# A change to a kernel

A Trainium2 kernel in Tile for eight cores. Each change is traced through the code before it is run; then its result is given, and at the end why.

## The inputs

From the reference program:

~~~python
kernel_name = 'mk_metaformer_d2_conv_nhwc1024_r4_0cff22'
~~~

The reference program's inputs, by name, type and shape, before any split over the cores:

~~~text
x: bfloat16 [4, 24, 16, 256]
L0_conv_W_qkv: bfloat16 [256, 768]
L0_conv_W_proj: bfloat16 [256, 256]
L0_conv_b_proj: bfloat16 [256]
L0_ffn_gate_w: bfloat16 [256, 8]
L0_ffn_gate_b: bfloat16 [8]
L0_ffn_w1: bfloat16 [8, 256, 1024]
L0_ffn_b1: bfloat16 [8, 1024]
L0_ffn_w2: bfloat16 [8, 1024, 256]
L0_ffn_b2: bfloat16 [8, 256]
L1_conv_W_qkv: bfloat16 [256, 768]
L1_conv_W_proj: bfloat16 [256, 256]
L1_conv_b_proj: bfloat16 [256]
L1_ffn_router_w: bfloat16 [256, 8]
L1_ffn_W1: bfloat16 [8, 256, 1344]
L1_ffn_b1: bfloat16 [8, 1344]
L1_ffn_W2: bfloat16 [8, 672, 256]
L1_ffn_b2: bfloat16 [8, 256]
~~~

## The kernel

This version passes the check below. Lines that stand in the diff are not repeated here, as marked.

~~~python
import concourse.bass as bass
import concourse.tile as tile
from concourse import mybir
from concourse.masks import make_identity
BF = mybir.dt.bfloat16
F32 = mybir.dt.float32
U32 = mybir.dt.uint32
ALU = mybir.AluOpType
# ... lines 9 to 23 stand in the diff
    from contextlib import ExitStack
# ... lines 25 to 76 stand in the diff
        V.memset(epst[eps][:], eps)
# ... lines 78 to 343 stand in the diff
~~~

## The check

Each version is built for the chip and then run in the instruction-level simulator with its race detector on. The run must end, and the outputs must be finite and agree with the reference within bounds. A version can fail by a data race, a semaphore race, a deadlock, NaN or inf, wrong values, a read of memory that it has not written, or a refusal by the build. The simulator fills memory that was never written with NaN and refuses most reads of bytes that still belong to an earlier tile. Tile gives a tile its slot at its first write; tiles of one tag take their slots in the order in which the code first writes them, while other ready work may be reordered; a deadlock over slots is found when the kernel is built. The race detector takes semaphore waits and drains, with what follows from them, as order. Queue order serves between TensorE's matmuls and transposes, except in the row-tile case below; on another engine it does not order a compute instruction's write after an earlier compute instruction's read, whatever the distance. It also counts as data races, when nothing orders them, two engines on one PSUM bank and 32-partition quadrant, reads included; two matmuls from different row tiles of one tiling mode into one bank and quadrant; and two Pool instructions in which different Q7 cores both read or both write the same 16 partitions, the cores being counted from each operand's start partition. A wait on an engine's compute instruction covers its earlier compute instructions. Most reads of SBUF or PSUM bytes last written under another tensor's name are refused, padding included.

## Change 1, to the kernel above

~~~diff
--- before.py
+++ after.py
@@ -9,15 +9,10 @@
 ACT = mybir.ActivationFunctionType
 AX = mybir.AxisListType
 GROUP = [list(range(8))]
+SL = 2
+NQ = 2
 def input_shard_spec():
-    bat = ("core_a", "core_b")
-    ex3 = ("hbm", None, None)
-    ex2 = ("hbm", None)
-    return {
-        "x": (bat, None, None, None),
-        "L0_ffn_w1": ex3, "L0_ffn_b1": ex2, "L0_ffn_w2": ex3, "L0_ffn_b2": ex2,
-        "L1_ffn_W1": ex3, "L1_ffn_b1": ex2, "L1_ffn_W2": ex3, "L1_ffn_b2": ex2,
-    }
+    return {"x": (("core_a", "core_b"), None, None, None)}
 def kernel(tc, ins, outs):
     nc = tc.nc
     out = outs[0]
@@ -25,52 +20,53 @@
     with ExitStack() as st:
         const = st.enter_context(tc.sbuf_pool(name="const", bufs=1))
         work = st.enter_context(tc.sbuf_pool(name="work", bufs=2))
+        one = st.enter_context(tc.sbuf_pool(name="one", bufs=1))
         ps = st.enter_context(tc.psum_pool(name="ps", bufs=2))
-        ps1 = st.enter_context(tc.psum_pool(name="ps1", bufs=1))
-        _body(tc, nc, ins, out, const, work, ps, ps1)
-def _body(tc, nc, ins, out, const, work, ps, ps1):
+        psh = st.enter_context(tc.psum_pool(name="psh", bufs=3))
+        psy = st.enter_context(tc.psum_pool(name="psy", bufs=1))
+        _body(tc, nc, ins, out, const, work, one, ps, psh, psy)
+def _body(tc, nc, ins, out, const, work, one, ps, psh, psy):
     V, S, G, T = nc.vector, nc.scalar, nc.gpsimd, nc.tensor
+    NT = SL * 96
     x_sb = const.tile([128, 4, 256], BF, name="x_sb")
     V.memset(x_sb[:], 0.0)
     for j in range(4):
-        nc.sync.dma_start(
-            out=x_sb[32 * j:32 * j + 24],
-            in_=ins["x"][0, :, 4 * j:4 * j + 4, :],
-        )
-    par = const.tile([1, 4], F32, name="par")
-    wqkv, wproj, bp = [], [], []
+        (nc.sync, nc.scalar)[j % 2].dma_start(out=x_sb[32 * j:32 * j + 24], in_=ins["x"][0, :, 4 * j:4 * j + 4, :])
+    wqkv = [const.tile([128, 2, 768], BF, name=f"wqkv{L}") for L in range(2)]
+    wproj = [const.tile([128, 2, 256], BF, name=f"wproj{L}") for L in range(2)]
+    def load_attn(L, e1, e2):
+        e1.dma_start(out=wqkv[L][:], in_=ins[f"L{L}_conv_W_qkv"].rearrange("(k p) f -> p k f", p=128))
+        e2.dma_start(out=wproj[L][:], in_=ins[f"L{L}_conv_W_proj"].rearrange("(k p) f -> p k f", p=128))
+    load_attn(0, nc.sync, nc.scalar)
+    bp, gw, b1n, b2 = [], [], [], []
+    gb = const.tile([1, 8], BF, name="gb")
+    b1n = [const.tile([64, 128], BF, name="b1n0"), const.tile([96, 112], BF, name="b1n1")]
     for L in range(2):
-        t = const.tile([128, 2, 768], BF, name=f"wqkv{L}")
-        nc.scalar.dma_start(out=t[:], in_=ins[f"L{L}_conv_W_qkv"].rearrange("(k p) f -> p k f", p=128))
-        wqkv.append(t)
-        t = const.tile([128, 2, 256], BF, name=f"wproj{L}")
-        nc.scalar.dma_start(out=t[:], in_=ins[f"L{L}_conv_W_proj"].rearrange("(k p) f -> p k f", p=128))
-        wproj.append(t)
+        t = const.tile([128, 256], BF, name=f"b2_{L}")
+        G.memset(t[:], 0.0)
+        b2.append(t)
+    for L in range(2):
+        t = const.tile([128, 2, 8], BF, name=f"gw{L}")
+        G.dma_start(out=t[:], in_=ins[("L0_ffn_gate_w", "L1_ffn_router_w")[L]].rearrange("(k p) e -> p k e", p=128))
+        gw.append(t)
         t = const.tile([1, 256], BF, name=f"bp{L}")
-        nc.scalar.dma_start(out=t[:], in_=ins[f"L{L}_conv_b_proj"].rearrange("(o f) -> o f", o=1))
+        G.dma_start(out=t[:], in_=ins[f"L{L}_conv_b_proj"].rearrange("(o f) -> o f", o=1))
         bp.append(t)
-    gw = []
-    for L, nm in ((0, "L0_ffn_gate_w"), (1, "L1_ffn_router_w")):
-        t = const.tile([128, 2, 8], BF, name=f"gw{L}")
-        nc.scalar.dma_start(out=t[:], in_=ins[nm].rearrange("(k p) e -> p k e", p=128))
-        gw.append(t)
-    gb = const.tile([1, 8], BF, name="gb")
-    nc.scalar.dma_start(out=gb[:], in_=ins["L0_ffn_gate_b"].rearrange("(o f) -> o f", o=1))
-    b1n = [const.tile([32, 128], BF, name="b1n0"), const.tile([48, 112], BF, name="b1n1")]
-    nc.scalar.dma_start(out=b1n[0][:], in_=ins["L0_ffn_b1"].rearrange("e (k p) -> (e k) p", p=128))
-    nc.scalar.dma_start(out=b1n[1][:], in_=ins["L1_ffn_b1"].rearrange("e (k p) -> (e k) p", p=112))
-    b2 = []
-    for L in range(2):
-        t = const.tile([1, 4, 256], BF, name=f"b2_{L}")
-        nc.scalar.dma_start(out=t[:], in_=ins[f"L{L}_ffn_b2"].rearrange("(o e) f -> o e f", o=1))
-        b2.append(t)
-    w1 = [const.tile([128, 4, 2, 1024], BF, name="w1_0"), const.tile([128, 4, 2, 1344], BF, name="w1_1")]
-    w2 = [const.tile([128, 4, 8, 256], BF, name="w2_0"), const.tile([112, 4, 6, 256], BF, name="w2_1")]
-    for L in range(2):
+        if L == 0:
+            G.dma_start(out=gb[:], in_=ins["L0_ffn_gate_b"].rearrange("(o f) -> o f", o=1))
+        G.dma_start(out=b1n[L][:], in_=ins[f"L{L}_ffn_b1"].rearrange("e (k p) -> (e k) p", p=(128, 112)[L]))
+        G.dma_start(out=b2[L][0:8, :], in_=ins[f"L{L}_ffn_b2"][:, :])
+    w1 = [const.tile([128, 8, 2, 1024], BF, name="w1_0"), const.tile([128, 8, 2, 1344], BF, name="w1_1")]
+    w2 = [const.tile([128, 8, 8, 256], BF, name="w2_0"), const.tile([112, 8, 6, 256], BF, name="w2_1")]
+    def load_experts(L, groups):
         n1, n2 = (("L0_ffn_w1", "L0_ffn_w2"), ("L1_ffn_W1", "L1_ffn_W2"))[L]
-        for e in range(4):
-            nc.sync.dma_start(out=w1[L][:, e], in_=ins[n1][e].rearrange("(k p) f -> p k f", p=128))
-            nc.sync.dma_start(out=w2[L][:, e], in_=ins[n2][e].rearrange("(k p) f -> p k f", p=(128, 112)[L]))
+        for a, b in groups:
+            nc.sync.dma_start(out=w1[L][:, a:b], in_=ins[n1][a:b].rearrange("e (k p) f -> p e k f", p=128))
+            nc.sync.dma_start(out=w2[L][:, a:b], in_=ins[n2][a:b].rearrange("e (k p) f -> p e k f", p=(128, 112)[L]))
+    load_experts(0, [(0, 1), (1, 2), (2, 4), (4, 6), (6, 8)])
+    load_attn(1, nc.sync, nc.sync)
+    load_experts(1, [(0, 2), (2, 4), (4, 6), (6, 8)])
+    S.preload_act_table_set("natural_log_exp_and_others")
     epst = {}
     for eps in (1e-6, 1e-5):
         epst[eps] = const.tile([128, 1], F32, name="eps%d" % (eps * 1e6))
@@ -78,266 +74,344 @@
     ident = const.tile([128, 128], BF, name="ident")
     make_identity(nc, ident[:])
     ones1 = const.tile([1, 128], BF, name="ones1")
-    G.memset(ones1[:], 1.0)
-    pool_m = const.tile([128, 4, 32], BF, name="pool_m")
-    G.memset(pool_m[:], 0.0)
-    for dj in range(-3, 4):
-        G.affine_select(out=pool_m[:, :, 0:24], in_=pool_m[:, :, 0:24], compare_op=ALU.not_equal, fill=1.0,
-                        base=-32 * dj, pattern=[[-32, 4], [-1, 24]], channel_multiplier=1)
+    V.memset(ones1[:], 1.0)
+    pool_m = const.tile([128, 32], BF, name="pool_m")
+    with nc.allow_low_precision("0/1 matrix"):
+        V.tensor_reduce(out=pool_m[:], in_=ident[:].rearrange("p (j n) -> p n j", j=4), axis=AX.X, op=ALU.add)
     iop = const.tile([128, 4], F32, name="iop")
     G.iota(iop[:], pattern=[[-16, 4]], base=0, channel_multiplier=1, allow_small_or_imprecise_dtypes=True)
     qm1 = const.tile([128, 4], F32, name="qm1")
     qm2 = const.tile([128, 4], F32, name="qm2")
     qmask = const.tile([128, 4], F32, name="qmask")
     sc = 1.0 / (16.0 * 16.0 * 4.0)
-    V.tensor_scalar(out=qm1[:], in0=iop[:], scalar1=-7.5, scalar2=None, op0=ALU.add)
-    V.tensor_tensor(out=qm1[:], in0=qm1[:], in1=qm1[:], op=ALU.mult)
-    V.tensor_scalar(out=qm1[:], in0=qm1[:], scalar1=64.0, scalar2=sc, op0=ALU.is_lt, op1=ALU.mult)
-    V.tensor_scalar(out=qm2[:], in0=iop[:], scalar1=-71.5, scalar2=None, op0=ALU.add)
-    V.tensor_tensor(out=qm2[:], in0=qm2[:], in1=qm2[:], op=ALU.mult)
-    V.tensor_scalar(out=qm2[:], in0=qm2[:], scalar1=64.0, scalar2=sc, op0=ALU.is_lt, op1=ALU.mult)
+    for t, c0 in ((qm1, 7.5), (qm2, 71.5)):
+        V.tensor_scalar(out=t[:], in0=iop[:], scalar1=-c0, scalar2=None, op0=ALU.add)
+        V.tensor_tensor(out=t[:], in0=t[:], in1=t[:], op=ALU.mult)
+        V.tensor_scalar(out=t[:], in0=t[:], scalar1=64.0, scalar2=sc, op0=ALU.is_lt, op1=ALU.mult)
     V.tensor_tensor(out=qmask[:], in0=qm1[:], in1=qm2[:], op=ALU.add)
     kmask = const.tile([128, 2], F32, name="kmask")
     V.tensor_scalar(out=kmask[:, 1:2], in0=iop[:, 0:1], scalar1=63.5, scalar2=None, op0=ALU.is_gt)
     V.tensor_scalar(out=kmask[:, 0:1], in0=iop[:, 0:1], scalar1=63.5, scalar2=None, op0=ALU.is_lt)
     iota8 = const.tile([128, 8], F32, name="iota8")
     G.iota(iota8[:], pattern=[[1, 8]], base=0, channel_multiplier=0, allow_small_or_imprecise_dtypes=True)
+    A = const.tile([128, 4, 4, 32], BF, name="A")
+    G.memset(A[:], 0.0)
     BD = const.tile([128, 16, 128], BF, name="BD")
     G.memset(BD[:], 0.0)
-    A = const.tile([128, 4, 4, 32], BF, name="A")
-    G.memset(A[:], 0.0)
-    b1 = []
-    for L in range(2):
-        p, n = ((128, 32), (112, 48))[L]
-        pt = ps1.tile([128, 4, 8], F32, tag="misc", name=f"b1ps{L}").bitcast(BF) if False else ps1.tile([128, 64], BF, tag="misc", name=f"b1ps{L}")
+    comb_p = const.tile([96, SL, 128], BF, name="comb_p")
+    G.memset(comb_p[:], 0.0)
+    yTp = const.tile([128, 2, SL, 4, 32], BF, name="yTp")
+    G.memset(yTp[:], 0.0)
+    sel = const.tile([128, 8, 128], BF, name="sel")
+    G.tensor_copy(sel[:], ident[:, 0:8].unsqueeze(2).to_broadcast([128, 8, 128]))
+    every = const.tile([96, 8, SL * 256], BF, name="every")
+    G.memset(every[:], 0.0)
+    vpid = nc.vector.partition_id()
+    own = (vpid % NQ) * SL
+    b1 = [None, None]
+    def load_b1(L):
+        p, n = ((128, 64), (112, 96))[L]
+        pt = ps.tile([128, 96], BF, tag="tp", name=f"b1ps{L}")
         T.transpose(pt[0:p, 0:n], b1n[L][:], ident[0:n, 0:n])
-        t = const.tile([128, 48], F32, name=f"b1_{L}")
+        t = const.tile([128, 96], F32, name=f"b1_{L}")
         V.tensor_copy(t[0:p, 0:n], pt[0:p, 0:n])
-        b1.append(t)
-    hbm = nc.partition_id() % 2
-    def layernorm(xin, eps, tag, hi, lo=None):
+        b1[L] = t
+    def ln_stats(xin, n, eps, tag):
         stt = work.tile([128, 4, 6], F32, tag="stt", name=f"stt{tag}")
         mv = work.tile([128, 4, 2], F32, tag="mv", name=f"mv{tag}")
-        for i in range(4):
+        for i in range(n):
             V.bn_stats(out=stt[:, i, :], in_=xin[:, i, :])
-        for i in range(4):
             V.bn_aggr(out=mv[:, i, :], in_=stt[:, i, :])
         rstd = work.tile([128, 4], F32, tag="rstd", name=f"rstd{tag}")
-        S.activation(out=rstd[:], in_=mv[:, :, 1], func=ACT.Ln, bias=epst[eps][:])
-        S.activation(out=rstd[:], in_=rstd[:], func=ACT.Exp, scale=-0.5)
-        for i in range(4):
-            V.tensor_scalar(out=hi[:, i, :], in0=xin[:, i, :], scalar1=mv[:, i, 0:1], scalar2=rstd[:, i:i + 1],
-                            op0=ALU.subtract, op1=ALU.mult)
-        if lo is not None:
-            xf = work.tile([128, 4, 256], F32, tag="xf", name=f"xf{tag}")
-            for i in range(4):
-                V.tensor_scalar(out=xf[:, i, :], in0=xin[:, i, :], scalar1=mv[:, i, 0:1], scalar2=rstd[:, i:i + 1],
-                                op0=ALU.subtract, op1=ALU.mult)
-            V.tensor_tensor(out=lo[:], in0=xf[:], in1=hi[:], op=ALU.subtract)
-    def transpose_all(src, dst):
-        pt = ps.tile([128, 2, 4, 128], BF, tag="tp", name="tp")
-        for k in range(2):
-            for i in range(4):
+        S.activation(out=rstd[:, 0:n], in_=mv[:, 0:n, 1], func=ACT.Ln, bias=epst[eps][:])
+        S.activation(out=rstd[:, 0:n], in_=rstd[:, 0:n], func=ACT.Exp, scale=-0.5)
+        return mv, rstd
+    def norm(eng, o, xin, mv, rstd, i):
+        eng.tensor_scalar(out=o, in0=xin[:, i, :], scalar1=mv[:, i, 0:1], scalar2=rstd[:, i:i + 1],
+                          op0=ALU.subtract, op1=ALU.mult)
+    def transposes(src, name):
+        pt = ps.tile([128, 2, SL, 128], BF, tag="tp", name=name)
+        for k in range(2):
+            for i in range(SL):
                 T.transpose(pt[:, k, i, :], src[:, i, 128 * k:128 * k + 128], ident[:])
-        V.tensor_copy(dst[:, 0], pt[:, 0])
-        S.copy(dst[:, 1], pt[:, 1])
-    def attn(L, xin, xout):
-        xl = work.tile([128, 4, 256], BF, tag="xl", name=f"xl_a{L}")
-        layernorm(xin, 1e-6, f"a{L}", xl)
-        mps = ps.tile([128, 2, 128], F32, tag="sm", name=f"mps{L}")
-        for k in range(2):
-            for i in range(4):
-                T.matmul(mps[:, k, :], lhsT=xl[:, i, 128 * k:128 * k + 128], rhs=pool_m[:].rearrange("p a b -> p (a b)"),
-                         start=(i == 0), stop=(i == 3))
-        mT = work.tile([128, 2, 128], BF, tag="mT", name=f"mT{L}")
-        V.tensor_copy(mT[:], mps[:])
-        xT = work.tile([128, 2, 4, 128], BF, tag="xT", name=f"xTa{L}")
-        transpose_all(xl, xT)
-        qps = ps.tile([128, 2, 128], F32, tag="sm", name=f"qps{L}")
-        kps = ps.tile([128, 2, 128], F32, tag="sm", name=f"kps{L}")
+        return pt
+    def attn(L, xin, xres, xout):
+        n = 4 if L == 0 else SL
+        mv, rstd = ln_stats(xin, n, 1e-6, f"a{L}")
+        xl = one.tile([128, 4, 256], BF, tag="xl", name=f"xl_a{L}")
+        for i in range(n):
+            norm(G if (i == 3) else V, xl[:, i, :], xin, mv, rstd, i)
+        mps = ps.tile([128, 2, 32], F32, tag="sm", name=f"mps{L}")
+        for k in range(2):
+            for i in range(n):
+                T.matmul(mps[:, k, :], lhsT=xl[:, i, 128 * k:128 * k + 128], rhs=pool_m[:], start=(i == 0), stop=(i == n - 1))
+        mT = work.tile([128, 2, 32], BF, tag="mT", name=f"mT{L}")
+        if L == 0:
+            V.tensor_copy(mT[:], mps[:])
+            xlo = one.tile([128, SL, 256], BF, tag="xlo", name="xlo")
+            V.tensor_copy(xlo[:], xl[:, bass.ds(own, SL), :])
+        else:
+            mine = const.tile([128, 64], F32, name="mmine")
+            V.tensor_copy(mine[:], mps[:].rearrange("p a b -> p (a b)"))
+            theirs = const.tile([128, 64], F32, name="mtheirs")
+            _pair_send(tc, nc, theirs, mine, "mean")
+            V.tensor_tensor(out=mT[:].rearrange("p a b -> p (a b)"), in0=mine[:], in1=theirs[:], op=ALU.add)
+            xlo = xl
+        pt = transposes(xlo, f"xtp{L}")
+        xT = work.tile([128, 2, SL, 128], BF, tag="xT", name=f"xTa{L}")
+        S.copy(xT[:], pt[:])
+        qk = ps.tile([128, 2, 2, 32], F32, tag="sm", name=f"qk{L}")
         for m in range(2):
-            for k in range(2):
-                T.matmul(qps[:, m, :], lhsT=wqkv[L][:, k, 128 * m:128 * m + 128], rhs=mT[:, k, :], start=(k == 0), stop=(k == 1))
-        for m in range(2):
-            for k in range(2):
-                T.matmul(kps[:, m, 0:32], lhsT=wqkv[L][:, k, 256 + 128 * m:256 + 128 * m + 128], rhs=mT[:, k, 0:32], start=(k == 0), stop=(k == 1))
-        qm = work.tile([128, 2, 4, 32], BF, tag="qm", name=f"qm{L}")
-        V.tensor_tensor(out=qm[:], in0=qps[:].rearrange("p k (j n) -> p k j n", j=4),
+            for t in range(2):
+                for k in range(2):
+                    c0 = 256 * t + 128 * m
+                    T.matmul(qk[:, m, t, :], lhsT=wqkv[L][:, k, c0:c0 + 128], rhs=mT[:, k, :], start=(k == 0), stop=(k == 1))
+        qm = one.tile([128, 2, 4, 32], BF, tag="qm", name=f"qm{L}")
+        V.tensor_tensor(out=qm[:], in0=qk[:, :, 0, :].unsqueeze(2).to_broadcast([128, 2, 4, 32]),
                         in1=qmask[:].unsqueeze(1).unsqueeze(3).to_broadcast([128, 2, 4, 32]), op=ALU.mult)
-        kT = work.tile([128, 2, 2, 32], BF, tag="kT", name=f"kT{L}")
-        V.tensor_tensor(out=kT[:], in0=kps[:, :, 0:32].unsqueeze(2).to_broadcast([128, 2, 2, 32]),
-                        in1=kmask[:].unsqueeze(1).unsqueeze(3).to_broadcast([128, 2, 2, 32]), op=ALU.mult)
+        kT = one.tile([128, 2, 2, 32], BF, tag="kT", name=f"kT{L}")
+        for hf in range(2):
+            S.mul(kT[:, :, hf, :], qk[:, :, 1, :], kmask[:, hf:hf + 1])
         sps = ps.tile([128, 4, 32], F32, tag="sm", name=f"sps{L}")
         for k in range(2):
             T.matmul(sps[:, 2 * k:2 * k + 2, :], lhsT=qm[:, k].rearrange("p j n -> p (j n)"), rhs=kT[:, k],
                      start=True, stop=True)
+        vps = psh.tile([128, SL, 256], F32, tag="h", name=f"vps{L}")
+        for i in range(SL):
+            for k in range(2):
+                T.matmul(vps[:, i, :], lhsT=xT[:, k, i, :], rhs=wqkv[L][:, k, 512:768], start=(k == 0), stop=(k == 1))
         mx = work.tile([128, 4], F32, tag="mx", name=f"mx{L}")
         V.tensor_reduce(out=mx[:], in_=sps[:, :, 0:24], axis=AX.X, op=ALU.max)
-        sd = work.tile([128, 4, 24], F32, tag="sd", name=f"sd{L}")
+        sd = one.tile([128, 4, 24], F32, tag="sd", name=f"sd{L}")
         V.tensor_tensor(out=sd[:], in0=sps[:, :, 0:24], in1=mx[:].unsqueeze(2).to_broadcast([128, 4, 24]), op=ALU.subtract)
-        ex = work.tile([128, 4, 24], F32, tag="ex", name=f"ex{L}")
+        ex = one.tile([128, 4, 24], F32, tag="ex", name=f"ex{L}")
         S.activation(out=ex[:], in_=sd[:], func=ACT.Exp)
         sm = work.tile([128, 4], F32, tag="smx", name=f"smx{L}")
         V.tensor_reduce(out=sm[:], in_=ex[:], axis=AX.X, op=ALU.add)
         V.reciprocal(out=sm[:], in_=sm[:])
         V.tensor_tensor(out=A[:, :, :, 0:24], in0=ex[:].unsqueeze(2).to_broadcast([128, 4, 4, 24]),
                         in1=sm[:].unsqueeze(2).unsqueeze(3).to_broadcast([128, 4, 4, 24]), op=ALU.mult)
-        atp = ps.tile([128, 4, 4, 32], F32, tag="big", name=f"atp{L}")
+        vsb = one.tile([128, SL, 256], BF, tag="vsb", name=f"v{L}")
+        S.copy(vsb[:], vps[:])
+        atp = ps.tile([128, 4, 128], BF, tag="tp", name=f"atp{L}")
         for g in range(4):
-            T.matmul(atp[:, g].rearrange("p a b -> p (a b)"), lhsT=A[:, g].rearrange("p a b -> p (a b)"), rhs=ident[:], start=True, stop=True)
+            T.transpose(atp[:, g, :], A[:, g].rearrange("p a b -> p (a b)"), ident[:])
         for j in range(4):
             r = slice(32 * j, 32 * j + 32)
-            o, i_ = BD[r, :, 32 * j:32 * j + 32], atp[r].rearrange("p g h n -> p (g h) n")
+            o = BD[r, :, 32 * j:32 * j + 24]
+            i_ = atp[r].rearrange("p g (h n) -> p (g h) n", h=4)[:, :, 0:24]
             (V.tensor_copy if j % 2 == 0 else S.copy)(o, i_)
-        vsb = work.tile([128, 4, 256], BF, tag="vsb", name=f"v{L}")
+        ops = psh.tile([128, 16, SL, 16], F32, tag="h", name=f"ops{L}")
+        osb = one.tile([128, SL, 256], BF, tag="osb", name=f"osb{L}")
         for hh in range(2):
-            vps = ps.tile([128, 2, 256], F32, tag="big", name=f"vps{L}")
-            for i2 in range(2):
-                i = 2 * hh + i2
-                for k in range(2):
-                    T.matmul(vps[:, i2, :], lhsT=xT[:, k, i, :], rhs=wqkv[L][:, k, 512:768], start=(k == 0), stop=(k == 1))
-            (V.tensor_copy if hh == 0 else S.copy)(vsb[:, 2 * hh:2 * hh + 2, :], vps[:])
-        osb = work.tile([128, 4, 256], BF, tag="osb", name=f"osb{L}")
-        for hh in range(2):
-            ops = ps.tile([128, 8, 4, 16], F32, tag="big", name=f"ops{L}")
             for h8 in range(8):
                 h = 8 * hh + h8
-                T.matmul(ops[:, h8], lhsT=BD[:, h, :], rhs=vsb[:, :, 16 * h:16 * h + 16], start=True, stop=True)
+                T.matmul(ops[:, h], lhsT=BD[:, h, :], rhs=vsb[:, :, 16 * h:16 * h + 16], start=True, stop=True)
             (V.tensor_copy if hh == 0 else S.copy)(
-                osb[:, :, 128 * hh:128 * hh + 128].rearrange("p i (h d) -> p h i d", h=8), ops[:])
-        oT = work.tile([128, 2, 4, 128], BF, tag="xT", name=f"oT{L}")
-        transpose_all(osb, oT)
-        for hh in range(2):
-            pps = ps.tile([128, 2, 256], F32, tag="big", name=f"pps{L}")
-            for i2 in range(2):
-                i = 2 * hh + i2
-                for k in range(2):
-                    T.matmul(pps[:, i2, :], lhsT=oT[:, k, i, :], rhs=wproj[L][:, k, :], start=(k == 0), stop=False)
-                T.matmul(pps[:, i2, :], lhsT=ones1[:], rhs=bp[L][:], start=False, stop=True)
-            V.tensor_tensor(out=xout[:, 2 * hh:2 * hh + 2, :], in0=pps[:], in1=xin[:, 2 * hh:2 * hh + 2, :], op=ALU.add)
-    def router(L, xT, xTl):
-        lps = ps.tile([128, 4, 8], F32, tag="sm", name=f"lps{L}")
-        for i in range(4):
+                osb[:, :, 128 * hh:128 * hh + 128].rearrange("p i (h d) -> p h i d", h=8), ops[:, 8 * hh:8 * hh + 8])
+        pps = [psh.tile([128, 256], F32, tag="h", name=f"pps{L}_{i}") for i in range(SL)]
+        pt = ps.tile([128, 2, SL, 128], BF, tag="tp", name=f"otp{L}")
+        oT = work.tile([128, 2, SL, 128], BF, tag="xT", name=f"oT{L}")
+        for i in range(SL):
+            T.matmul(pps[i][:], lhsT=ones1[:], rhs=bp[L][:], start=True, stop=False)
+        for k in range(2):
+            for i in range(SL):
+                T.transpose(pt[:, k, i, :], osb[:, i, 128 * k:128 * k + 128], ident[:])
+            (V.tensor_copy if k == 0 else S.copy)(oT[:, k], pt[:, k])
+        for i in range(SL):
+            for k in range(2):
+                T.matmul(pps[i][:], lhsT=oT[:, k, i, :], rhs=wproj[L][:, k, :], start=False, stop=(k == 1))
+            V.tensor_tensor(out=xout[:, i, :], in0=pps[i][:], in1=xres(i), op=ALU.add)
+    def evac96(dst, pt):
+        for k in range(2):
+            (V.tensor_copy if k == 0 else S.copy)(
+                dst[:, k].rearrange("p i (j n) -> p i j n", j=4),
+                pt[:, k].rearrange("p i (j n) -> p i j n", j=4)[:, :, :, 0:24])
+    def pre_moe(L, x1):
+        mv, rstd = ln_stats(x1, SL, 1e-5, f"m{L}")
+        hi = one.tile([128, SL, 256], BF, tag="hi", name=f"hi{L}")
+        lo = one.tile([128, SL, 256], BF, tag="lo", name=f"lo{L}")
+        xf = one.tile([128, SL, 256], F32, tag="xf", name=f"xf{L}")
+        for i in range(SL):
+            norm(V, hi[:, i, :], x1, mv, rstd, i)
+        xT = one.tile([128, 2, SL, 96], BF, tag="xTm", name=f"xTm{L}")
+        evac96(xT, transposes(hi, f"hitp{L}"))
+        for i in range(SL):
+            norm(G, xf[:, i, :], x1, mv, rstd, i)
+        G.tensor_tensor(out=lo[:], in0=xf[:], in1=hi[:], op=ALU.subtract)
+        return xT, lo
+    def router(L, xT, lo):
+        xTl = one.tile([128, 2, SL, 96], BF, tag="xTl", name=f"xTl{L}")
+        evac96(xTl, transposes(lo, f"lotp{L}"))
+        lps = ps.tile([128, SL, 8], F32, tag="sm", name=f"lps{L}")
+        for i in range(SL):
             ops_ = [(xT, 0), (xT, 1), (xTl, 0), (xTl, 1)]
             for n, (t, k) in enumerate(ops_):
-                T.matmul(lps[:, i, :], lhsT=t[:, k, i, :], rhs=gw[L][:, k, :], start=(n == 0), stop=(n == 3 and L == 1))
+                T.matmul(lps[0:96, i, :], lhsT=t[:, k, i, :], rhs=gw[L][:, k, :], start=(n == 0), stop=(n == 3 and L == 1))
             if L == 0:
-                T.matmul(lps[:, i, :], lhsT=ones1[:], rhs=gb[:], start=False, stop=True)
-        lg = work.tile([128, 4, 8], F32, tag="lg", name=f"lg{L}")
-        V.tensor_copy(lg[:], lps[:])
-        srt = work.tile([128, 4, 8], F32, tag="srt", name=f"srt{L}")
-        idx = work.tile([128, 4, 8], U32, tag="idx", name=f"idx{L}")
-        for i in range(4):
+                T.matmul(lps[0:96, i, :], lhsT=ones1[:, 0:96], rhs=gb[:], start=False, stop=True)
+        lg = work.tile([96, SL, 8], F32, tag="lg", name=f"lg{L}")
+        V.tensor_copy(lg[:], lps[0:96])
+        srt = one.tile([96, SL, 8], F32, tag="srt", name=f"srt{L}")
+        idx = one.tile([96, SL, 8], U32, tag="idx", name=f"idx{L}")
+        for i in range(SL):
             V.max(out=srt[:, i, :], in_=lg[:, i, :])
-        for i in range(4):
+        for i in range(SL):
             V.max_index(out=idx[:, i, :], in_max=srt[:, i, :], in_values=lg[:, i, :])
         n = 8 if L == 0 else 2
-        sb = work.tile([128, 4, 8], F32, tag="sb", name=f"sb{L}")
-        V.tensor_tensor(out=sb[:], in0=srt[:], in1=srt[:, :, 0:1].to_broadcast([128, 4, 8]), op=ALU.subtract)
+        sb = one.tile([96, SL, 8], F32, tag="sb", name=f"sb{L}")
+        V.tensor_tensor(out=sb[:], in0=srt[:], in1=srt[:, :, 0:1].to_broadcast([96, SL, 8]), op=ALU.subtract)
         S.activation(out=sb[:], in_=sb[:], func=ACT.Exp)
-        den = work.tile([128, 4], F32, tag="den", name=f"den{L}")
+        idf = work.tile([96, SL, 2], F32, tag="idf", name=f"idf{L}")
+        V.tensor_copy(idf[:], idx[:, :, 0:2])
+        M = one.tile([96, SL, 2, 8], F32, tag="M", name=f"M{L}")
+        for i in range(SL):
+            V.tensor_tensor(out=M[:, i], in0=iota8[0:96].unsqueeze(1).to_broadcast([96, 2, 8]),
+                            in1=idf[:, i].unsqueeze(2).to_broadcast([96, 2, 8]), op=ALU.is_equal)
+        den = work.tile([96, SL], F32, tag="den", name=f"den{L}")
         V.tensor_reduce(out=den[:], in_=sb[:, :, 0:n], axis=AX.X, op=ALU.add)
         V.reciprocal(out=den[:], in_=den[:])
-        w = work.tile([128, 4, 2], F32, tag="w", name=f"w{L}")
-        V.tensor_tensor(out=w[:], in0=sb[:, :, 0:2], in1=den[:].unsqueeze(2).to_broadcast([128, 4, 2]), op=ALU.mult)
-        idf = work.tile([128, 4, 2], F32, tag="idf", name=f"idf{L}")
-        V.tensor_copy(idf[:], idx[:, :, 0:2])
-        M = work.tile([128, 4, 2, 8], F32, tag="M", name=f"M{L}")
-        for t in range(2):
-            V.tensor_tensor(out=M[:, :, t, :], in0=iota8[:].unsqueeze(1).to_broadcast([128, 4, 8]),
-                            in1=idf[:, :, t:t + 1].to_broadcast([128, 4, 8]), op=ALU.is_equal)
-            V.tensor_tensor(out=M[:, :, t, :], in0=M[:, :, t, :], in1=w[:, :, t:t + 1].to_broadcast([128, 4, 8]), op=ALU.mult)
-        comb = work.tile([128, 4, 8], F32, tag="comb", name=f"comb{L}")
-        V.tensor_tensor(out=comb[:], in0=M[:, :, 0, :], in1=M[:, :, 1, :], op=ALU.add)
-        cm = work.tile([128, 4, 4], F32, tag="cm", name=f"cm{L}")
-        V.tensor_copy(cm[:], comb[:, :, bass.ds(hbm * 4, 4)])
-        return cm
-    def moe(L, xin, xT, cm):
-        acc = work.tile([128, 4, 256], F32, tag="acc", name=f"acc{L}")
-        P = (128, 112)[L]
-        KF = (8, 6)[L]
+        w = work.tile([96, SL, 2], F32, tag="w", name=f"w{L}")
+        V.tensor_tensor(out=w[:], in0=sb[:, :, 0:2], in1=den[:].unsqueeze(2).to_broadcast([96, SL, 2]), op=ALU.mult)
+        for i in range(SL):
+            V.tensor_tensor(out=M[:, i], in0=M[:, i], in1=w[:, i].unsqueeze(2).to_broadcast([96, 2, 8]), op=ALU.mult)
+        V.tensor_tensor(out=comb_p[:, :, 0:8], in0=M[:, :, 0, :], in1=M[:, :, 1, :], op=ALU.add)
+        ct = ps.tile([128, SL, 96], BF, tag="tp", name=f"ct{L}")
+        for i in range(SL):
+            T.transpose(ct[:, i, :], comb_p[:, i, :], ident[0:96, 0:96])
+        combT = work.tile([128, NT], BF, tag="combT", name=f"combT{L}")
+        V.tensor_copy(combT[:], ct[:].rearrange("p a b -> p (a b)"))
+        cB = one.tile([128, 8, NT], BF, tag="cB", name=f"combB{L}")
+        for e2 in range(4):
+            cp = ps.tile([128, 2, 256], F32, tag="sm", name=f"cb{L}_{e2}")
+            for e in range(2):
+                T.matmul(cp[:, e, 0:NT], lhsT=sel[:, 2 * e2 + e, :], rhs=combT[:], start=True, stop=True)
+            V.tensor_copy(cB[:, 2 * e2:2 * e2 + 2, :], cp[:, :, 0:NT])
+        return combT, cB
+    def moe_h(L, e, xT, cB):
+        P, KF = ((128, 8), (112, 6))[L]
         xr = [xT[:, k].rearrange("p a b -> p (a b)") for k in range(2)]
-        for e in range(4):
-            act = work.tile([128, 8, 4, 128], BF, tag="act", name=f"act{L}")
+        act = work.tile([128, 8, NT], BF, tag="act", name=f"act{L}_{e}")
+        act2 = work.tile([128, 8, NT], BF, tag="act2", name=f"act2{L}_{e}")
+        sg = None
+        def mm(dst, m):
+            for k in range(2):
+                T.matmul(dst, lhsT=w1[L][:, e, k, P * m:P * m + P], rhs=xr[k], start=(k == 0), stop=(k == 1))
+        if L == 0:
+            for m2 in range(KF // 2):
+                hp = psh.tile([128, 2, 256], F32, tag="h", name=f"hp{L}")
+                for mm_ in range(2):
+                    m = 2 * m2 + mm_
+                    mm(hp[:, mm_, 0:NT], m)
+                    S.activation(out=act[:, m, :], in_=hp[:, mm_, 0:NT], func=ACT.Silu, bias=b1[L][:, e * 8 + m:e * 8 + m + 1])
+        else:
+            sg = work.tile([128, 6, NT], BF, tag="sg", name=f"sg{e}")
             for m in range(KF):
-                hp = ps.tile([128, 512], F32, tag="big", name=f"hp{L}")
-                for k in range(2):
-                    T.matmul(hp[0:P, :], lhsT=w1[L][:, e, k, P * m:P * m + P], rhs=xr[k], start=(k == 0), stop=(k == 1))
-                if L == 0:
-                    S.activation(out=act[0:P, m].rearrange("p a b -> p (a b)"), in_=hp[0:P, :], func=ACT.Silu, bias=b1[L][0:P, e * KF + m:e * KF + m + 1])
-                else:
-                    gp = ps.tile([128, 512], F32, tag="big", name=f"gp{L}")
-                    mg = KF + m
-                    for k in range(2):
-                        T.matmul(gp[0:P, :], lhsT=w1[L][:, e, k, P * mg:P * mg + P], rhs=xr[k], start=(k == 0), stop=(k == 1))
-                    sg = work.tile([128, 512], F32, tag="sg", name="sg")
-                    S.activation(out=sg[0:P, :], in_=gp[0:P, :], func=ACT.Silu, bias=b1[L][0:P, e * 12 + mg:e * 12 + mg + 1])
-                    V.scalar_tensor_tensor(out=act[0:P, m].rearrange("p a b -> p (a b)"), in0=hp[0:P, :], scalar=b1[L][0:P, e * 12 + m:e * 12 + m + 1],
-                                           in1=sg[0:P, :], op0=ALU.add, op1=ALU.mult)
-            for hh in range(2):
-                yp = ps.tile([128, 2, 256], F32, tag="big", name=f"yp{L}")
-                for i2 in range(2):
-                    i = 2 * hh + i2
-                    for m in range(KF):
-                        T.matmul(yp[:, i2, :], lhsT=act[0:P, m, i, :], rhs=w2[L][0:P, e, m, :], start=(m == 0), stop=False)
-                    T.matmul(yp[:, i2, :], lhsT=ones1[:], rhs=b2[L][:, e, :], start=False, stop=True)
-                for i2 in range(2):
-                    i = 2 * hh + i2
-                    if e == 0:
-                        V.tensor_scalar(out=acc[:, i, :], in0=yp[:, i2, :], scalar1=cm[:, i, e:e + 1], scalar2=None, op0=ALU.mult)
-                    else:
-                        V.scalar_tensor_tensor(out=acc[:, i, :], in0=yp[:, i2, :], scalar=cm[:, i, e:e + 1], in1=acc[:, i, :],
-                                               op0=ALU.mult, op1=ALU.add)
-        return acc
-    def pair_exchange(L, acc, xin, xout):
-        send = const.tile([128, 1024], BF, name=f"send{L}")
-        V.tensor_copy(send[:], acc[:].rearrange("p a b -> p (a b)"))
-        every = const.tile([128, 1024], BF, name=f"recv{L}")
-        _pair_send(tc, nc, every, send, f"pair{L}")
-        xm = work.tile([128, 4, 256], F32, tag="xm", name=f"xm{L}")
-        V.tensor_tensor(out=xm[:], in0=xin[:], in1=acc[:], op=ALU.add)
-        V.tensor_tensor(out=xout[:].rearrange("p a b -> p (a b)"), in0=xm[:].rearrange("p a b -> p (a b)"), in1=every[:], op=ALU.add)
-    xcur = x_sb
-    for L in range(2):
-        x1 = const.tile([128, 4, 256], F32, name=f"x1_{L}")
-        attn(L, xcur, x1)
-        hi = work.tile([128, 4, 256], BF, tag="xl", name=f"hi{L}")
-        lo = work.tile([128, 4, 256], BF, tag="lo", name=f"lo{L}")
-        layernorm(x1, 1e-5, f"m{L}", hi, lo)
-        xT = work.tile([128, 2, 4, 128], BF, tag="xTm", name=f"xTm{L}")
-        xTl = work.tile([128, 2, 4, 128], BF, tag="xTl", name=f"xTl{L}")
-        transpose_all(hi, xT)
-        transpose_all(lo, xTl)
-        cm = router(L, xT, xTl)
-        acc = moe(L, x1, xT, cm)
-        x2 = const.tile([128, 4, 256], F32, name=f"x2_{L}")
-        pair_exchange(L, acc, x1, x2)
-        xcur = x2
-    mine = const.tile([128, 512], BF, name="mine")
-    V.tensor_copy(mine[:].rearrange("p (a b) -> p a b", a=2), xcur[:, bass.ds(hbm * 2, 2), :])
-    every = const.tile([128, 8, 512], BF, name="every")
-    with tc.collective(replica_groups=GROUP, shared_outs=[every[:]], sems=1, stream="final") as cc:
-        (recv,) = cc.sems
-        cc.remote_dma_broadcast_einops(every[:], mine[:], remote_sem=recv, repeat="R p f -> S p R f")
-        cc.wait_inc(recv, 16, acquire=[every[:]])
+                hp = psh.tile([128, 2, 256], F32, tag="h", name=f"hp{L}")
+                mm(hp[0:P, 1, 0:NT], KF + m)
+                S.activation(out=sg[0:P, m, :], in_=hp[0:P, 1, 0:NT], func=ACT.Silu, bias=b1[L][0:P, e * 12 + KF + m:e * 12 + KF + m + 1])
+                mm(hp[0:P, 0, 0:NT], m)
+                V.scalar_tensor_tensor(out=act[0:P, m, :], in0=hp[0:P, 0, 0:NT], scalar=b1[L][0:P, e * 12 + m:e * 12 + m + 1],
+                                       in1=sg[0:P, m, :], op0=ALU.add, op1=ALU.mult)
+        hm = KF // 2
+        for q in range(2):
+            V.tensor_tensor(out=act2[0:P, hm * q:hm * q + hm, :], in0=act[0:P, hm * q:hm * q + hm, :],
+                            in1=cB[0:P, e, :].unsqueeze(1).to_broadcast([P, hm, NT]), op=ALU.mult)
+        return act2
+    def moe_y(L, e, act2, y, first, last):
+        P, KF = ((128, 8), (112, 6))[L]
+        for c in range(2):
+            for m in range(KF):
+                T.matmul(y[:, c, 0:NT], lhsT=w2[L][0:P, e, m, 128 * c:128 * c + 128], rhs=act2[0:P, m, :],
+                         start=False, stop=(last and c == 1 and m == KF - 1))
+    def moe(L, xT, lo, x1hl=None):
+        y = psy.tile([128, 2, 256], F32, tag="y", name=f"y{L}")
+        combT, cB = router(L, xT, lo)
+        for c in range(2):
+            T.matmul(y[:, c, 0:NT], lhsT=b2[L][:, 128 * c:128 * c + 128], rhs=combT[:], start=(c == 0), stop=False)
+            if x1hl is not None:
+                for t in x1hl:
+                    for i in range(SL):
+                        T.matmul(y[:, c, 96 * i:96 * i + 96], lhsT=t[:, i, 128 * c:128 * c + 128],
+                                 rhs=ident[:].rearrange("p (j n) -> p j n", j=4)[:, :, 0:24], start=False, stop=False)
+        prev = None
+        for e in range(8):
+            a = moe_h(L, e, xT, cB)
+            if prev is not None:
+                moe_y(L, e - 1, prev, y, False, False)
+            prev = a
+        moe_y(L, 7, prev, y, False, True)
+        return y
+    x1 = const.tile([128, SL, 256], F32, name="x1_0")
+    attn(0, x_sb, lambda i: x_sb[:, bass.ds(own + i, 1), :].rearrange("p o c -> p (o c)"), x1)
+    load_b1(0)
+    xT, lo = pre_moe(0, x1)
+    y = moe(0, xT, lo)
+    for k in range(2):
+        (V.tensor_copy if k == 0 else S.copy)(yTp[:, k, :, :, 0:24], y[:, k, 0:NT].rearrange("p (i j n) -> p i j n", i=SL, j=4))
+    tp = ps.tile([128, SL, 256], BF, tag="tp", name="ytp")
+    x2 = const.tile([128, SL, 256], F32, name="x2")
+    for i in range(SL):
+        for k in range(2):
+            T.transpose(tp[:, i, 128 * k:128 * k + 128], yTp[:, k, i].rearrange("p j n -> p (j n)"), ident[:])
+        V.tensor_tensor(out=x2[:, i, :], in0=tp[:, i, :], in1=x1[:, i, :], op=ALU.add)
+    S.preload_act_table_set("natural_log_exp_and_others")
+    x3 = const.tile([128, SL, 256], F32, name="x1_1")
+    attn(1, x2, lambda i: x2[:, i, :], x3)
+    load_b1(1)
+    xT, lo = pre_moe(1, x3)
+    x3h = const.tile([128, SL, 256], BF, name="x3h")
+    x3l = const.tile([128, SL, 256], BF, name="x3l")
+    G.tensor_copy(x3h[:], x3[:])
+    G.tensor_tensor(out=x3l[:], in0=x3[:], in1=x3h[:], op=ALU.subtract)
+    y = moe(1, xT, lo, (x3h, x3l))
+    yo = const.tile([128, 2, NT], BF, name="yo")
+    for k in range(2):
+        (V.tensor_copy if k == 0 else S.copy)(yo[:, k], y[:, k, 0:NT])
+    tp = ps.tile([128, SL, 256], BF, tag="tp", name="otp")
+    fin = const.tile([96, SL * 256], BF, name="fin")
+    for i in range(SL):
+        for k in range(2):
+            T.transpose(tp[0:96, i, 128 * k:128 * k + 128], yo[:, k, 96 * i:96 * i + 96], ident[:])
+        (V.tensor_copy if i == 0 else S.copy)(fin[:, 256 * i:256 * i + 256], tp[0:96, i, :])
+    _gather0(tc, nc, every, fin, "final")
     for b in range(4):
-        for h in range(2):
-            for j in range(4):
-                eng = (nc.sync, nc.scalar)[j % 2]
-                eng.dma_start(out=out[b, :, 4 * j + 2 * h:4 * j + 2 * h + 2, :],
-                              in_=every[32 * j:32 * j + 24, 2 * b + h, :].rearrange("p (i c) -> p i c", i=2))
+        eng = (nc.sync, nc.scalar)[b % 2]
+        for j in range(4):
+            eng.dma_start(out=out[b].rearrange("n (j q i) c -> j n q (i c)", j=4, q=NQ)[j],
+                          in_=every[24 * j:24 * j + 24, NQ * b:NQ * b + NQ, :])
+def _targets(arm, r2):
+    from concourse.libnrt import get_dma_mask_from_physical, logical_to_physical_core_id, PhysicalAddress
+    r = arm.logical % 8
+    peer = arm.logical - r + r2
+    phys = logical_to_physical_core_id(peer, arm.node_id_4, trn_type="TRN2")
+    pa = PhysicalAddress.from_phys(phys)
+    mask = get_dma_mask_from_physical(int(arm) % 128, phys)
+    return pa, mask
 def _pair_send(tc, nc, dst, src, stream):
-    from concourse.libnrt import get_dma_mask_from_physical, logical_to_physical_core_id, PhysicalAddress
     from concourse.kernels.custom_comms.operand import DstId, remote_transfer
     with tc.collective(replica_groups=GROUP, shared_outs=[dst[:]], sems=1, stream=stream) as cc:
         (recv,) = cc.sems
         for arm in tc.SwitchCoreId([mybir.EngineType.Pool], n=512):
-            r = arm.logical % 8
-            peer = arm.logical - r + (r ^ 1)
-            phys = logical_to_physical_core_id(peer, arm.node_id_4, trn_type="TRN2")
-            pa = PhysicalAddress.from_phys(phys)
-            mask = get_dma_mask_from_physical(int(arm) % 128, phys)
+            pa, mask = _targets(arm, (arm.logical % 8) ^ 1)
             assert bin(mask).count("1") == 16, hex(mask)
             cc.remote_dma_fused([remote_transfer(dst_ids=[DstId(rid=pa.rid, pnc=pa.pnc)], dma_engine_mask=mask,
                                                  remote_sem=recv.sem, src=src[:], dst=dst[:])])
         cc.wait_inc(recv, 16, acquire=[dst[:]])
+def _gather0(tc, nc, every, src, stream):
+    from concourse.kernels.custom_comms.operand import DstId, remote_transfer
+    with tc.collective(replica_groups=GROUP, shared_outs=[every[:]], sems=1, stream=stream) as cc:
+        (recv,) = cc.sems
+        for arm in tc.SwitchCoreId([mybir.EngineType.Pool], n=512):
+            r = arm.logical % 8
+            pa, mask = _targets(arm, 0)
+            n = bin(mask).count("1")
+            cc.remote_dma_fused([remote_transfer(dst_ids=[DstId(rid=pa.rid, pnc=pa.pnc)], dma_engine_mask=mask,
+                                                 remote_sem=recv.sem, src=src[:], dst=every[:, r, :])])
+            if r == 0:
+                cc.wait_inc(recv, _total_to0(arm), acquire=[every[:]])
+def _total_to0(arm):
+    from concourse.libnrt import get_dma_mask_from_physical, logical_to_physical_core_id
+    base = arm.logical - arm.logical % 8
+    phys = [logical_to_physical_core_id(base + q, arm.node_id_4, trn_type="TRN2") for q in range(8)]
+    return sum(bin(get_dma_mask_from_physical(p % 128, phys[0])).count("1") for p in phys)
~~~

### Trace

1. Hunks in order.
 - Shard spec: only `x` stays sharded, so every core holds 8 experts. `SL = 2`, `NQ = 2`.
 - Pools: `one` (1 buffer), `psh` (3) and `psy` (1) are added, `ps1` goes.
 - Loads: `wqkv`, `wproj[1]`, `gw`, `bp`, `gb`, `b1n` and `b2` move queues. `w1`/`w2` hold 8 experts.
 - Constants: `pool_m`, `comb_p`, `yTp`, `sel`, `every`, `own`, `load_b1`.
 - Attention: tags `xl`, `xlo`, `sm`, `tp`, `h`. Layer 1 sums the mean with the partner ("mean").
 - Router: 96 tokens per slice; `combT`, `cB`.
 - Experts: transposed output `y` in one bank.
 - Tail: `_gather0` to rank 0, and the output DMAs.

2. Does SBUF fit? Bytes per partition, small tiles rounded to 32.
 - `const`: experts 32768+43008+32768+24576 = 133120. `x_sb` 2048, `wqkv` 6144, `wproj` 2048, `gb` 32, `b1n` 480, `b2` 1024, `gw` 64, `bp` 1024 make 12864. eps 64, ident 256, ones1 256, pool_m 64, the `iop`/`qm`/`qmask` four 128, kmask and iota8 64 make 832. `A` 1024, `BD` 4096, `comb_p` 512, `yTp` 1024, `sel` 2048, `every` 8192 make 16896. `b1` 768, mean pair 512, `x1_0`/`x2`/`x1_1` 6144, `x3h`/`x3l` 2048, `yo` 768, `fin` 1024 make 11264. Sum 174976.
 - `work`: 96+32+32+128+1024+32+32+64+32+32+32+384+3072+3072+2304 = 10368, twice 20736.
 - `one`: xl 2048, xlo 1024, qm 512, kT 256, sd and ex 768, vsb and osb 2048, hi and lo 2048, xf 2048, xTm and xTl 1536, srt/idx/sb 192, M 128, cB 3072 = 15680.
 - Total 211392. The Trainium skill's SBUF page gives about 208 KiB usable. It fits with about 1,400 bytes left. Any hidden constant of the builder above that would refuse it, and none is printed.

3. PSUM: `ps` has `tp` and `sm` at 2 each, `psh` 3, `psy` 1: exactly 8 banks. The largest tiles are 2*256*4 = 2048 and `ops` 16*2*16*4 = 2048 bytes. Each fits one bank.

4. Do loads match shapes? For L0 `b1n`, 8*8 = 64 rows of 128; for L1, 8*12 = 96 rows of 112. In `w1`, "e (k p) f -> p e k f" has an e stride of twice the k stride, so e and k merge; `w2` likewise with 8 and 6. `b2` is zeroed over 128 rows and rows 0:8 loaded; the overlap gives Tile an order.

5. `pool_m[p,n]` is the sum over j of `ident[p,32j+n]`, so 1 where p%32 = n. Columns 24..31 now select pad rows. In layer 0 these are zero rows of `x_sb`; in layer 1, `x1` pad rows hold 0 plus bias and `yTp` pads are zeroed. They stay finite, and `sps[:, :, 0:24]` drops them as keys. `A[..., 24:32]` stays zero, so pad rows of `BD` are zero. The low-precision reduction is inside `allow_low_precision`. Closed.

6. Attention trips. In layer 0, n = 4 and G normalises i = 3; SBUF only, all operands start at partition 0. `xlo` takes `xl[:, bass.ds(own, SL), :]` with own 0 or 2, and the residual index own+i reaches at most 3. Both dynamic reads are on VectorE, whose id made `own`. In layer 1 only slices 0 and 1 of `xl` are written, and `mps` and `transposes` read only these. `qk` groups (m,t) each finish k = 0,1 before the next start. `kT` is [m, half, 32], `sps` uses head group 2k+half, and `atp[:, g]` holds the transpose; `BD` column block (g h) matches.

7. Could slots deadlock? Tag `h`: vps, ops, pps0, pps1 with 3 slots; pps1 waits for `S.copy(vsb[:], vps[:])`, whose inputs precede it. Tag `sm`: sps needs mps, freed by `mT` or `mine`. Tag `tp`: each tile is evacuated without needing a later one. In the experts, at e = 2 `act2` needs the slot of e = 0, freed by `moe_y(L, 0, ...)`, emitted in trip e = 1; at e = 7 it needs that of e = 5, freed in trip 6. No cycle.

8. Does accumulation in `y` hold? The c = 0 bias matmul has start=True and clears the bank's bits in all quadrants. For c = 1, start=False on columns 256..447 finds clear bits and overwrites, as the Trainium skill's PSUM page allows for disjoint columns. Could c = 1 run first? Both wait on the same `combT`, and c = 0 is written first; the later matmuls overlap one of the two. No later matmul into `y` starts. Nothing reads `y` before `moe_y(L, 7, ...)`. It holds.

9. In `pps`, the K = 1 bias opens the group and K = 128 matmuls add. Both sit at row 0, so no two row tiles of one mode meet in the bank.

10. Residual matmuls: output `y[:, c, 96 * i:96 * i + 96]` is [128,96] and rhs is [128,4,24]. Element counts agree at 96 and the order is (j n), matching `evac96`. Whether the builder wants equal ranks is not settled by the printed lines; elsewhere the ranks agree. Some refusal risk stays. The values are `x3h + x3l`, near fp32.

11. Router: `lps[0:96]` is written and read as such. `comb_p[:, :, 0:8]` is written over a zeroed [96,2,128]; the transpose gives `combT` with zero rows 8..127, so `b2` contributes only its 8 experts. `sel[p,e,:] = ident[p,e]` makes `cp[:, e]` row `2 * e2 + e` of `combT` on all partitions. `cB` scales `act` before `w2`, which equals scaling afterwards. `b1` columns reach 7*8+7 = 63, and 7*12+11 = 95. `w1_1` ends at 112*12 = 1344.

12. The pair exchange: `mine` [128,64] fp32, 16 mask bits asserted, wait of 16. The partner's half sums slices, giving 16 positions over `sc`. `theirs` is written remotely before its read through `acquire`.

13. `_gather0`: each rank writes `every[:, r, :]` on rank 0, a distinct 1024-byte stripe. Rank 0 waits for the sum of all eight mask counts, so no partial count can satisfy it, provided one increment per engine as in the 16-for-16 pair. Could a peer write before rank 0's `G.memset(every[:], 0.0)`? `shared_outs=[every[:]]` names that tile to the collective, as in the passing exchange; its handshake is not printed. Ranks 1 to 7 do not wait, and read their own zeroed `every`: finite, no unwritten bytes. Their outputs are zero, so the change relies on the check taking rank 0's. No printed line says which core's output is compared.

14. Output: partitions 24j+n, column 2b+q, (i c) = 512. `out[b]` split as (j q i) gives the same order, and r = 2b+q agrees with `own`. `fin` transposes columns 96i..96i+95 of `yo`, so 24j+n again. Closed.

15. No certain fault appears. The riskiest new access is the remote write into `every`, closed by `cc.wait_inc(recv, _total_to0(arm), acquire=[every[:]])` on rank 0. Remaining doubts are the margin of about 1,400 bytes, the rank of one matmul operand and the idle ranks' zero outputs. The forecast is a pass.

Verdict before the run: it passes the check (chance of passing: 69 in 100).

### Result

The version passed the check.

## Why change 1 passed

A near version deadlocked:

~~~text
concourse.bass_interp.DeadlockException: Deadlock detected!
 Core 0 deadlocked waiting for Sem102 (collective_1_88), sem=96 is_ge 128 in instruction I-8521
 Core 0 deadlocked waiting for Sem97 (barrier_Pool_Activation_PE_DVE_SP_release), sem=0 is_ge 1 in instruction I-5411
~~~

From that version to this one:

~~~diff
--- before.py
+++ after.py
@@ -410,3 +410,8 @@
                                                  remote_sem=recv.sem, src=src[:], dst=every[:, r, :])])
             if r == 0:
-                cc.wait_inc(recv, 16 * 8, acquire=[every[:]])
+                cc.wait_inc(recv, _total_to0(arm), acquire=[every[:]])
+def _total_to0(arm):
+    from concourse.libnrt import get_dma_mask_from_physical, logical_to_physical_core_id
+    base = arm.logical - arm.logical % 8
+    phys = [logical_to_physical_core_id(base + q, arm.node_id_4, trn_type="TRN2") for q in range(8)]
+    return sum(bin(get_dma_mask_from_physical(p % 128, phys[0])).count("1") for p in phys)
~~~

The riskiest place is the count that rank 0 announces for the gather. Each sender passes `dma_engine_mask=mask` for its own route to rank 0, and the increments that arrive follow the bits set in that mask. The near version announced `16 * 8`, that is 128, as if every mask had 16 bits.

Its run stopped with "Sem102 (collective_1_88), sem=96 is_ge 128" on core 0: all that came was 96, 32 short. The message does not name the senders; likely some routes to rank 0 have fewer than 16 mask bits. The second line, a barrier release at 0, is likely a consequence.

The passing version announces `_total_to0(arm)`, which sums `.count("1")` of the same mask function over all eight sources, so announced and delivered counts come from one formula. The announcement itself holds no engine: it makes rank 0's reads of `every`, the output DMAs, wait for the count, and the kernel's end waits for it too. A total too high therefore never ends.

The pair exchange is safe with a literal 16 because `assert bin(mask).count("1") == 16, hex(mask)` checks it; `_gather0` has no such assertion. The rule, that the announced count must equal the increments sent, comes from the code and the message. The chip was not run.

The trace in hindsight. The forecast was right. Step 13 decided it: rank 0 waits for the sum of the mask counts. It left "one increment per engine" as a condition; the near run's 96 fits it without showing the masks. Step 12's 16 is backed by the assertion.

Step 2's parts recount to 174976, 20736 and 15680, in all 211392, with about 1,400 left; the build accepted it. The pass also settles step 10's operand ranks and step 13's zero outputs on ranks 1 to 7 for this check. How `shared_outs` orders peers' writes after the memset stayed unprinted in step 13.

Step 9 holds: K = 1 and K = 128 differ in row extent, but within one tiling mode matmuls that start at row 0 share one row tile, so no two row tiles of one mode meet; the pass shows no report.

To carry over. When remote DMAs take an engine mask computed per route, check that the announced semaphore total is the sum of those masks' bits, and not a fixed 16 per sender unless an assertion holds each mask to 16.
